# A change to a kernel

A Trainium2 kernel in Tile. Each change is traced through the code before it is run; then its result is given, and at the end why.

## The inputs

The reference program's inputs, by name, type and shape:

~~~text
x: float32 [12500, 128]
src: int32 [212500]
dst: int32 [212500]
edge_weight: float32 [212500]
L0_gnn_W1: float32 [128, 64]
L0_gnn_a_src1: float32 [64]
L0_gnn_a_dst1: float32 [64]
L0_gnn_b1: float32 [64]
L0_gnn_W2: float32 [64, 128]
L0_gnn_a_src2: float32 [128]
L0_gnn_a_dst2: float32 [128]
L0_gnn_b2: float32 [128]
L1_gnn_Wq: float32 [128, 128]
L1_gnn_bq: float32 [128]
L1_gnn_Wk: float32 [128, 128]
L1_gnn_bk: float32 [128]
L1_gnn_Wv: float32 [128, 128]
L1_gnn_bv: float32 [128]
L1_gnn_Wskip: float32 [128, 128]
L1_gnn_bskip: float32 [128]
L1_gnn_Wo: float32 [128, 128]
L1_gnn_bo: float32 [128]
L1_gnn_g1: float32 [128]
L1_gnn_b1: float32 [128]
L1_gnn_Wf1: float32 [128, 512]
L1_gnn_bf1: float32 [512]
L1_gnn_Wf2: float32 [512, 128]
L1_gnn_bf2: float32 [128]
L1_gnn_g2: float32 [128]
L1_gnn_b2: float32 [128]
L2_gnn_Wm: float32 [257, 128]
L2_gnn_bm: float32 [128]
L2_gnn_W1: float32 [256, 128]
L2_gnn_b1: float32 [128]
L2_gnn_W2: float32 [128, 128]
L2_gnn_b2: float32 [128]
~~~

## The kernel

This version passes the check below. Parts that the changes do not touch are left out, as marked.

~~~python
from contextlib import ExitStack
import concourse.bass as bass
import concourse.tile as tile
from concourse import mybir
from concourse.bass import ds
from concourse.masks import make_identity
from concourse._compat import with_exitstack
F32 = mybir.dt.float32
I32 = mybir.dt.int32
BF16 = mybir.dt.bfloat16
F8 = mybir.dt.float8e4
AF = mybir.ActivationFunctionType
ALU = mybir.AluOpType
AX = mybir.AxisListType
SPQ = mybir.EngineType.SP
ACTQ = mybir.EngineType.Activation
N = 12500
E = 212500
P = 128
T = (N + P - 1) // P
NP = T * P
LAST = N - (T - 1) * P
D = 128
HID = 64
H = 8
HD = D // H
FF = 512
CH = (E + P - 1) // P
U = 17
GS = 3
NG = (U + GS - 1) // GS
WB, WF = 3, 3
VW = U + WB + WF
EW = VW * P
RC = (CH + P - 1) // P
CP = RC * P
assert U * T >= CH
K = 16
SP_ = 125
SF = E // SP_
W = 340
NB = E // W
EP = max((U * (T - 1) + U + WF) * P + 1, CP * P)
D3 = 3 * D + 2
GT = 7
XW = D + H
HV = HD + 1
BIG = 1.0e30
FAR = 255.0
LN_EPS = 1e-5
SM_EPS = 1e-16
@with_exitstack
def gnn_kernel(ctx, tc, a, out):
    nc = tc.nc
    V, S, GP, PE, SY = nc.vector, nc.scalar, nc.gpsimd, nc.tensor, nc.sync
    PSUM = bass.MemoryType.PSUM
# ... lines 57 to 63 stand in the diff
    firsts_d = dram.tile([NB, 1], F32, name="firsts_d")
    list_d = dram.tile([T, 1], I32, name="list_d")
    gen_d = dram.tile([NP, XW], F32, name="gen_d")
    nf_d = dram.tile([5, P], BF16, name="nf_d")
    ww_d = dram.tile([3, D], BF16, name="ww_d")
    feat_d = dram.tile([T, 5, EW], BF16, name="feat_d")
    last_d = dram.tile([T, 5, EW], BF16, name="last_d")
    ewf_d = dram.tile([3, CP * P], BF16, name="ewf_d")
    first_d = dram.tile([1, (CP + 16) * P], BF16, name="first_d")
    xd = dram.tile([NP, D], F32, name="xd")
    x2d = dram.tile([NP, 2 * D], F32, name="x2d")
    st_d = dram.tile([T, P, VW * P], F8, name="st_d")
    se_d = dram.tile([T, P, VW * P], F8, name="se_d")
    t1 = dram.tile([NP, HID + 2], F32, name="t1")
# ... lines 78 to 82 left out
    ident = const.tile([P, P], F32, name="ident")
# ... lines 84 to 88 left out
    eps = const.tile([P, 1], F32, name="eps")
    V.memset(eps, LN_EPS)
    jslot_i = const.tile([P, K], I32, name="jslot_i")
    GP.iota(jslot_i, pattern=[[1, K]], base=0, channel_multiplier=0)
    jslot = const.tile([P, K], F32, name="jslot")
    V.tensor_copy(jslot, jslot_i)
    nid_i = const.tile([P, T], I32, name="nid_i")
    GP.iota(nid_i, pattern=[[P, T]], base=0, channel_multiplier=1)
    nid = const.tile([P, T], F32, name="nid")
    V.tensor_copy(nid, nid_i)
    AD = const.tile([P, T], F32, name="AD")
    MX = const.tile([P, T], F32, name="MX")
    RS = const.tile([P, T], F32, name="RS")
    NM = const.tile([P, T], F32, name="NM")
    IDX = const.tile([P, CP], I32, name="IDX")
    FIRST = const.tile([P, CP], BF16, name="FIRST")
    ADX = const.tile([P, T, 3, 2], BF16, name="ADX")
    FLAG = const.tile([P, T], I32, name="FLAG")
    LIST = const.tile([1, T], I32, name="LIST")
    NOV = const.tile([1, 1], I32, name="NOV")
    NCH = const.tile([1, T], I32, name="NCH")
    ROWG = const.tile([P, T], F32, name="ROWG")
    DEGG = const.tile([P, T], F32, name="DEGG")
# ... lines 112 to 117 stand in the diff
        di = ep.tile([SP_, SF], I32, name="di")
        ni = ep.tile([SP_, SF], I32, name="ni")
        si = ep.tile([SP_, SF], I32, name="si")
        SY.dma_start(di, flat(a["dst"]))
        SY.dma_start(si, flat(a["src"]))
        V.memset(ni[:, SF - 1:SF], N)
        SY.dma_start(ni[0:SP_ - 1, :],
                     a["dst"][1:1 + (SP_ - 1) * SF].rearrange("(p f) -> p f", f=SF))
        SY.dma_start(ni[SP_ - 1:SP_, 0:SF - 1],
                     a["dst"][(SP_ - 1) * SF + 1:E].rearrange("(p f) -> p f", p=1))
        df = ep.tile([SP_, SF], F32, name="df")
# ... lines 129 to 140 left out
        GP.iota(pad_i, pattern=[[1, EP - E]], base=4 * NP, channel_multiplier=0)
        pad2 = ep.tile([1, EP - E], F32, name="pad2")
        V.tensor_copy(pad2, pad_i)
        SY.dma_start(tail(dst_e), pad2)
        falls = ep.tile([SP_, SF], F32, name="falls")
        V.tensor_tensor(falls, ni, di, ALU.is_lt)
        nf = ep.tile([SP_, 1], F32, name="nf")
        V.tensor_reduce(nf, falls, AX.X, ALU.max)
        pf = psum([P, P], "mm", "pf")
        PE.matmul(pf[:1, :1], nf, ones[:SP_, :1], start=True, stop=True)
        unsorted = ep.tile([1, 1], I32, name="unsorted")
        V.tensor_copy(unsorted, pf[:1, :1])
# ... lines 153 to 273 stand in the diff
                        accum_out=nblk)
        blk = pool.tile([n, 1], F32, name=name + "bk")
        V.tensor_scalar(blk, nblk, -1.0, 0.0, op0=ALU.add, op1=ALU.max)
        blk_i = pool.tile([n, 1], I32, name=name + "bi")
        V.tensor_copy(blk_i, blk)
        db = pool.tile([n, W], F32, name=name + "db")
        GP.indirect_dma_start(out=db, out_offset=None, in_=blocks,
                              in_offset=bass.IndirectOffsetOnAxis(ap=blk_i[:, 0:1], axis=0))
        j2 = pool.tile([n, W], F32, name=name + "j2")
        within = pool.tile([n, 1], F32, name=name + "wi")
        V.tensor_scalar(j2, db, target, None, op0=ALU.is_lt, op1=ALU.add, accum_out=within)
# ... lines 285 to 418 stand in the diff
            V.tensor_copy(DEGG[:, ds(t, 1)], dg)
            pt = psum([P, P], "mm", "pt")
            PE.transpose(pt[:1, :], dg, ident)
            mxd = pp.tile([1, 1], F32, name="mxd")
            V.reduce_max(mxd, pt[:1, :], AX.X)
            mxi = pp.tile([1, 1], I32, name="mxi")
# ... lines 425 to 431 stand in the diff
    def norm(src, rs, nm):
        st = w_([P, V.BN_STATS_DIM], "st")
        V.bn_stats(st, src)
        mv = w_([P, V.BN_AGGR_DIM], "mv")
        V.bn_aggr(mv, st)
        yield
        S.activation(rs, mv[:, 1:2], AF.Sqrt, bias=eps)
        yield
        V.reciprocal(rs, rs)
        V.tensor_scalar(nm, mv[:, 0:1], rs, -1.0, op0=ALU.mult, op1=ALU.mult)
# ... lines 442 to 444 left out
        S.activation(h, x, AF.Relu, bias=NM[:, t:t + 1], scale=RS[:, t:t + 1])
        return h
    def pre(t, x):
        yield from norm(x, RS[:, t:t + 1], NM[:, t:t + 1])
        h = act_norm(t, x)
        yield
        return h
    def features(src, t, c=D):
# ... lines 453 to 459 left out
    def transposed(src, cols=D):
        pt = psum([P, 512], "mm", "pt")
        PE.transpose(pt[:cols, :P], src, ident)
        yield
        o = w_([P, P], "tp", bufs=4)
        S.copy(o[:cols, :], pt[:cols, :P])
        yield
        return o[:cols, :]
# ... lines 468 to 476 left out
    def rows(t):
        return slice(t * P, (t + 1) * P)
    def gat_begin(t, hT, wx, c, table):
        pm = psum([P, 512], "mm", "pm")
        PE.matmul(pm[:, :c + 2], hT, wx, start=True, stop=True)
        yield
        r = w_([P, D + 2], "gr")
        S.copy(r[:, :c], pm[:, :c])
        V.memset(r[:, c:c + 1], 1.0)
        V.tensor_copy(r[:, c + 1:c + 2], pm[:, c:c + 1])
        SY.dma_start(table[rows(t), :], r[:, :c + 2])
        am = w_([P, 2], "am")
        V.tensor_copy(am[:, 0:1], pm[:, c + 1:c + 2])
        e0 = w_([P, 1], "e0")
        V.tensor_add(e0, r[:, c + 1:c + 2], am[:, 0:1])
        V.scalar_tensor_tensor(am[:, 1:2], e0, 0.2, e0, op0=ALU.mult, op1=ALU.max)
        V.tensor_copy(AD[:, t:t + 1], am[:, 0:1])
        V.tensor_copy(MX[:, t:t + 1], am[:, 1:2])
        rest = w_([P, 2], "amr")
        V.tensor_copy(ADX[:, t, 0, :], am)
        V.tensor_tensor(rest, am, ADX[:, t, 0, :], ALU.subtract)
        V.tensor_copy(ADX[:, t, 1, :], rest)
        V.tensor_tensor(ADX[:, t, 2, :], rest, ADX[:, t, 1, :], ALU.subtract)
    def gat_end(r, c, bias):
        z = w_([P, 1], "z")
        V.tensor_scalar_add(z, r[:, c:c + 1], SM_EPS)
        V.reciprocal(z, z)
# ... lines 504 to 534 stand in the diff
        S.activation(o, o, AF.Relu)
        yield
        oT = yield from transposed(o, HID)
        yield from gat_begin(t, oT, w2x, D, t2)
    def after_gat2(t, r, x):
        o = gat_end(r, D, b02)
        xx = w_([P, 2 * D], "xx")
        V.tensor_add(xx[:, :D], x, o)
        V.tensor_add(xx[:, D:], xx[:, :D], bn2)
        SY.dma_start(x2d[rows(t), :], xx)
        yield
        hT = yield from transposed((yield from pre(t, xx[:, :D])))
        pm = psum([P, 512], "mm", "pm")
# ... lines 548 to 551 left out
        q, rest = pm[:, :D], w_([P, D], "rest")
# ... lines 553 to 576 left out
        pt = psum([P, 512], "mm", "pt")
# ... lines 578 to 580 left out
        hT = w_([P, 2 * P], "ha")
# ... lines 582 to 588 left out
        rs, nm = w_([P, 1], "rs"), w_([P, 1], "nm_")
        yield from norm(po, rs, nm)
        y = w_([P, D], "y")
        S.activation(y, po, AF.Identity, bias=nm, scale=rs)
        yield
        pt = psum([P, 512], "mm", "pt")
# ... lines 595 to 607 left out
        p2 = psum([P, 512], "mm", "p2")[:, :D]
        PE.matmul(p2, yT, ident, start=True, stop=False)
# ... lines 610 to 616 left out
        S.activation(u, p2, AF.Identity, bias=nm2, scale=rs2)
# ... lines 618 to 621 left out
        hT = yield from transposed((yield from pre(t, u)))
        pm = psum([P, 512], "mm", "pm")
# ... lines 624 to 630 left out
        hT = yield from transposed(act_norm(t, x))
        pm = psum([P, 512], "mm", "pm")
# ... lines 633 to 674 left out
    def listed(table, c, begin, chunk, wid, ew=False, dt=F32):
        with tc.tile_pool(name="loop", bufs=1) as lp, tc.tile_pool(name="edge", bufs=1) as ed:
# ... lines 677 to 814 left out
        acc, ew, ed = st["acc"][:, :D], st["ew"], st["ed"]
        for j in range(K):
            V.scalar_tensor_tensor(g[:, j, :], st["ww"], ew[:, j:j + 1], g[:, j, :],
                                   op0=ALU.mult, op1=ALU.add)
# ... lines 819 to 837 left out
                     saturate=False)
    def per_node(f, c, n):
        pm = by4("pm", "pm_st")
        PE.matmul(pm[:, :n, :].rearrange("p j e -> p (j e)"), NF, f[:, c * P:(c + n) * P],
                  start=True, stop=True)
        return pm
    def per_edge(f, c, n):
        pm = by4("pm", "pm_se")
        for j in range(n):
            PE.matmul(pm[:, j, :], f[:, (c + j) * P:(c + j + 1) * P], NF, start=True, stop=True)
# ... lines 848 to 853 stand in the diff
        banks = {}
        source, width = None, D
        made = True
        def __init__(self):
            self.rhs, self.gs, self.f, self.fa, self.x, self.n0 = {}, {}, {}, {}, {}, {}
            self.st, self.se = {}, {}
        def load(self, u):
            yield
        def load2(self, u):
            yield
# ... lines 864 to 932 left out
        def ends(self, t, post):
# ... lines 934 to 939 left out
            yield from post(t, r, self.x.pop(t, None))
        def listed_too(self, t, r):
            w = self.wids
            V.copy_predicated(r[:, :w], FLAG[:, t:t + 1].to_broadcast([P, w]), self.gt[:, :w])
        def summed(self, acc, w):
            pool = self.pool
            r3 = pool.tile([P, 2, XW], F32, name="r3")
            S.copy(r3[:, :, :w], acc[:, w:3 * w].rearrange("p (i c) -> p i c", i=2))
            yield
            r = pool.tile([P, XW], F32, name="r")
# ... lines 950 to 956 stand in the diff
                tc.tile_pool(name="ps_" + name, bufs=1, space=PSUM) as pp, tc.manual_schedule():
            ps_now, w.pool, w.table, w.wid, w.dt, w.wids = (pp, w.banks), pool, table, wid, dt, wids
            cal = {}
            def at(r, rank, g):
                cal.setdefault(r, []).append((rank, g))
            for u in range(T):
                r0 = u * RU
                at(r0 - RU, 0, w.load(u))
                at(r0 + RU - 4, 0, w.load2(u))
                for i, _ in enumerate(groups_of(u)):
                    at(r0 - RU + i * RG, 0, w.gather(u, i))
                    at(r0 + i * RG, 5, w.e1(u, i))
                    if w.e2_at is not None:
                        at(r0 + w.e2_at[i], 4, w.e2(u, i))
                if w.chain_at is not None:
                    at(r0 + w.chain_at, 3, w.chain(u))
                n = len(w.batches(u))
                rt = r0 + w.tile_at
                at(rt - RU, 0, w.tile_load(u))
                at(rt, 0, w.x_load(u))
# ... lines 977 to 982 stand in the diff
                live.sort(key=lambda g: g[0])
                live = [g for g in live if next(g[1], live) is not live]
                r += 1
    def nodes_of(pool, u):
        f = pool.tile([5, EW], BF16, name="fe", bufs=2)
        SY.dma_start(f[:, :U * P], feat_d[u, :, WB * P:(WB + U) * P])
        if u > 0:
            SY.dma_start(f[:, U * P:(U + WF) * P], feat_d[u - 1, :, (WB + U) * P:])
        if u + 1 < T:
            SY.dma_start(f[:, (U + WF) * P:], feat_d[u + 1, :, :WB * P])
        return f
    def spread(u, f, sts, c, n, each):
# ... lines 995 to 997 left out
        lo = max(c, U - WB)
        if u + 1 < T and lo < c + n:
            todo.append((u + 1, lo, U + WF + lo - (U - WB), c + n - lo))
        pm = {}
        lag = 0 if f is None else 2
        for i in range(len(todo) + lag):
            if i >= lag:
                t, c0, at, m = todo[i - lag]
# ... lines 1006 to 1008 left out
            if lag and 1 <= i <= len(todo):
                _, _, at, m = todo[i - 1]
# ... lines 1011 to 1068 left out
        pb = pb[:, :k * r].rearrange("p (s r) -> p s r", s=k)
# ... lines 1070 to 1089 left out
        def load(self, u):
            if self.made:
                self.f[u] = None
                self.st[u] = self.node_hots(u)
            else:
                self.f[u] = nodes_of(self.pool, u)
            yield
# ... lines 1097 to 1120 left out
                am = self.am[u] = pool.tile([P, U, 2], F32, name="am", bufs=3)
# ... lines 1122 to 1146 left out
            lo = self.lo[u] = pool.tile([P, U, 2], F32, name="lo")
# ... lines 1148 to 1181 left out
        bufs, source, width = 17, x2d, 2 * D
# ... lines 1183 to 1190 left out
        def load(self, u):
            self.st[u] = self.node_hots(u)
            for t in (u, u + 1):
                if t < T and t not in self.q:
                    self.q[t] = self.pool.tile([P, 3 * D], BF16, name="q", bufs=5)
                    SY.dma_start(self.q[t], tq[rows(t), :])
            yield
# ... lines 1198 to 1252 left out
    class maximum(Pass):
        feats, bufs, source, made, keep = last_d, 14, xd, False, False
# ... lines 1255 to 1259 left out
        def load(self, u):
            pool = self.pool
            e0, n = u * U * P, chunks_of(u) * P
            w = self.w[u] = pool.tile([9, U * P], BF16, name="w", bufs=3)
            for i in range(3):
                SY.dma_start(w[3 * i:3 * i + 3, :n], ewf_d[:, e0:e0 + n])
            n0 = self.n0[u] = pool.tile([P, U * P], BF16, name="n0", bufs=3)
            SY.dma_start(n0[:, :n], first_d[0, P + e0:P + e0 + n].partition_broadcast(P))
            yield
        def e1(self, u, i):
# ... lines 1270 to 1285 left out
            pt = by4("x", "pt_f")
# ... lines 1287 to 1299 left out
            return r
    class total(maximum):
        bufs, made = 24, True
        tile_at = 10
        banks = {"acc": 2, "mm": 2}
        def load(self, u):
            yield
        def e1(self, u, i):
            c0, m = groups_of(u)[i]
            for j in range(m):
# ... lines 1310 to 1316 stand in the diff
    edge_pass("attn", tkv, D + XW, F32, XW, attn(), after_attn)
    with tc.tile_pool(name="wwp", bufs=1) as wp:
        ww = wp.tile([P, D], F32, name="ww")
        SY.dma_start(ww, a["L2_gnn_Wm"][2 * D, :].partition_broadcast(P))
        def with_ww(g, mk, ng, st):
            st["ww"] = ww
            max_chunk(g, mk, ng, st)
        plain_listed(ts_, 3 * D, -BIG, True, with_ww)
    edge_pass("max", ts_, 3 * D, BF16, D + 1, maximum(), after_max)
    plain_listed(th, D3, 0.0, False, sum_chunk)
    edge_pass("sum", th, D3, BF16, D + 1, total(), after_sum)
def sort_edges(tc, a, dram, psum, ident, tri, src_e, ew_e, dst_e):
    nc = tc.nc
    V, S, G, PE, SY = nc.vector, nc.scalar, nc.gpsimd, nc.tensor, nc.sync
    B = SP_
# ... lines 1332 to 1334 left out
    def at(ix):
        return bass.IndirectOffsetOnAxis(ap=ix[:, 0:1], axis=0)
    def col(ap, e, n):
        return ap[ds(e, n)].rearrange("(p o) -> p o", o=1)
    with tc.tile_pool(name="sort", bufs=1) as sp:
        low = sp.tile([B, B], F32, name="low")
        V.memset(low, 1.0)
        G.affine_select(out=low, in_=low, compare_op=ALU.is_gt, fill=0.0, base=0,
                        pattern=[[-1, B]], channel_multiplier=1)
# ... lines 1344 to 1353 left out
            same = sp.tile([B, B], F32, name="same")
# ... lines 1355 to 1360 left out
            c0 = sp.tile([B, 1], F32, name="c0")
# ... lines 1362 to 1372 left out
        cnt = sp.tile([P, T], F32, name="cnt")
        SY.dma_start(cnt, cnt_d.rearrange("(p t) o -> p (t o)", p=P))
        run = sp.tile([P, T], F32, name="run")
        V.tensor_tensor_scan(run, cnt, zero, 0.0, op0=ALU.add, op1=ALU.add)
        pt = psum([P, P], "mm", "pt")
# ... lines 1378 to 1383 left out
        V.tensor_tensor_scan(runs, tots, zrow, 0.0, op0=ALU.add, op1=ALU.add)
        V.tensor_sub(runs, runs, tots)
        pb = psum([P, P], "mm", "pb")
        PE.transpose(pb[:, :1], runs, ident[:1, :1])
        base = sp.tile([P, 1], F32, name="base")
        V.tensor_copy(base, pb[:, :1])
        V.tensor_sub(run, run, cnt)
        V.tensor_scalar(run, run, base, None, op0=ALU.add)
# ... lines 1392 to 1437 left out
~~~

## The check

Each version is built for the chip and then run in the instruction-level simulator with its race detector on. The run must end, and the outputs must be finite and agree with the reference within bounds. A version can fail by a data race, a semaphore race, a deadlock, NaN or inf, wrong values, a read of memory that it has not written, or a refusal by the build. The simulator fills memory that was never written with NaN and refuses most reads of bytes that still belong to an earlier tile. Tile gives a tile its slot at its first write; tiles of one tag take their slots in the order in which the code first writes them, while other ready work may be reordered; a deadlock over slots is found when the kernel is built.

## Change 1, to the kernel above

~~~diff
--- before.py
+++ after.py
@@ -57,7 +57,7 @@
     dram = ctx.enter_context(tc.tile_pool(name="dram", bufs=1, space=bass.MemoryType.DRAM))
     const = ctx.enter_context(tc.tile_pool(name="const", bufs=1))
     psp = tc.tile_pool(name="ps", bufs=2, space=PSUM)
-    ps_now = psp.__enter__(), {"mm": 2, "b": 3}
+    ps_now = psp.__enter__(), {"mm": 2, "b": 2, "t": 2, "h": 2}
     src_e = dram.tile([EP, 1], F32, name="src_e")
     ew_e = dram.tile([EP, 1], F32, name="ew_e")
     dst_e = dram.tile([EP, 1], F32, name="dst_e")
@@ -112,6 +112,65 @@
     def psum(shape, tag, name):
         pool, banks = ps_now
         return pool.tile(shape, F32, tag=tag, name=name, bufs=banks[tag])
+    def load(name, shape, src):
+        w = const.tile(shape, F32, name="w_" + name)
+        S.dma_start(w, src)
+        return w
+    def mat(name):
+        return load(name, list(a[name].shape), a[name])
+    def line(ap):
+        return ap.rearrange("(o n) -> o n", o=1)
+    def col(name):
+        return load(name, [P, 1], a[name].rearrange("(p o) -> p o", o=1))
+    def row(name):
+        n = a[name].shape[0]
+        return load(name, [P, n], a[name].partition_broadcast(P))
+    w1x = const.tile([P, HID + 2], F32, name="w1x")
+    w2x = const.tile([HID, D + 2], F32, name="w2x")
+    avs = {}
+    for wx, cols, n in ((w1x, HID, "1"), (w2x, D, "2")):
+        S.dma_start(wx[:, :cols], a["L0_gnn_W" + n])
+        avs[n] = const.tile([cols, 2], F32, name="av" + n)
+        for i, c in enumerate(("src", "dst")):
+            S.dma_start(avs[n][:, i:i + 1],
+                        a[f"L0_gnn_a_{c}{n}"].rearrange("(p o) -> p o", o=1))
+    xpool = tc.tile_pool(name="xin", bufs=1)
+    xp = xpool.__enter__()
+    xs_in = []
+    for t0 in range(0, T, GT):
+        x = xp.tile([P, GT, D], F32, name=f"x{t0}")
+        n = min(GT, T - 1 - t0)
+        S.dma_start(x[:, :n, :],
+                    a["x"][t0 * P:(t0 + n) * P, :].rearrange("(t p) c -> p t c", p=P))
+        if n < GT:
+            V.memset(x[:, n, :], 0.0)
+            S.dma_start(x[:LAST, n, :], a["x"][(T - 1) * P:N, :])
+        xs_in.append(x)
+    wqkv = const.tile([P, 3 * D], F32, name="wqkv")
+    bqkv = const.tile([1, 3 * D], F32, name="bqkv")
+    for i, c in enumerate("qkv"):
+        S.dma_start(wqkv[:, i * D:(i + 1) * D], a["L1_gnn_W" + c])
+        S.dma_start(bqkv[:, i * D:(i + 1) * D], line(a["L1_gnn_b" + c]))
+    b01, b02 = row("L0_gnn_b1"), row("L0_gnn_b2")
+    wskip, wo = mat("L1_gnn_Wskip"), mat("L1_gnn_Wo")
+    wf1 = mat("L1_gnn_Wf1")
+    wf2 = load("wf2", [P, FF // P, D], a["L1_gnn_Wf2"].rearrange("(k p) c -> p k c", p=P))
+    bskip = col("L1_gnn_bskip")
+    bf1 = load("bf1", [P, FF // P], a["L1_gnn_bf1"].rearrange("(k p) -> p k", p=P))
+    bo = load("bo", [1, D], line(a["L1_gnn_bo"]))
+    bf2 = load("bf2", [1, D], line(a["L1_gnn_bf2"]))
+    g1, bn1, g2, bn2 = col("L1_gnn_g1"), col("L1_gnn_b1"), row("L1_gnn_g2"), row("L1_gnn_b2")
+    wres = const.tile([P, D], F32, name="wres")
+    bres = const.tile([1, D], F32, name="bres")
+    wd = load("wd", [P, D], a["L2_gnn_Wm"][0:D, :])
+    ws = load("ws", [P, D], a["L2_gnn_Wm"][D:2 * D, :])
+    bm = row("L2_gnn_bm")
+    wa = load("wa", [P, D], a["L2_gnn_W1"][0:D, :])
+    wb = load("wb", [P, D], a["L2_gnn_W1"][D:2 * D, :])
+    bh = load("bh", [P, 1], a["L2_gnn_b1"].rearrange("(p o) -> p o", o=1))
+    wu, bu = mat("L2_gnn_W2"), row("L2_gnn_b2")
+    wwr = const.tile([1, D], F32, name="wwr")
+    S.dma_start(wwr, a["L2_gnn_Wm"][2 * D:2 * D + 1, :])
     with tc.tile_pool(name="edges", bufs=1) as ep:
         flat = lambda ap: ap.rearrange("(p f) -> p f", p=SP_)
         dflat = lambda t: t[0:E, :].rearrange("(p f) o -> p (f o)", p=SP_)
@@ -153,121 +212,28 @@
         r_unsorted = nc.values_load(unsorted[0:1, 0:1], min_val=0, max_val=SP_)
     with tc.If(r_unsorted > 0):
         sort_edges(tc, a, dram, psum, ident, None, src_e, ew_e, dst_e)
-    def load(name, shape, src):
-        w = const.tile(shape, F32, name="w_" + name)
-        SY.dma_start(w, src)
-        return w
-    def mat(name):
-        return load(name, list(a[name].shape), a[name])
-    def line(ap):
-        return ap.rearrange("(o n) -> o n", o=1)
-    def col(name):
-        return load(name, [P, 1], a[name].rearrange("(p o) -> p o", o=1))
-    def row(name):
-        n = a[name].shape[0]
-        return load(name, [P, n], a[name].partition_broadcast(P))
-    w1x = const.tile([P, HID + 2], F32, name="w1x")
-    w2x = const.tile([HID, D + 2], F32, name="w2x")
-    SY.dma_start(w1x[:, :HID], a["L0_gnn_W1"])
-    SY.dma_start(w2x[:, :D], a["L0_gnn_W2"])
-    wqkv = const.tile([P, 3 * D], F32, name="wqkv")
-    bqkv = const.tile([1, 3 * D], F32, name="bqkv")
-    for i, c in enumerate("qkv"):
-        SY.dma_start(wqkv[:, i * D:(i + 1) * D], a["L1_gnn_W" + c])
-        SY.dma_start(bqkv[:, i * D:(i + 1) * D], line(a["L1_gnn_b" + c]))
-    S.mul(wqkv[:, :D], wqkv[:, :D], float(HD) ** -0.5)
-    S.mul(bqkv[:, :D], bqkv[:, :D], float(HD) ** -0.5)
-    b01, b02 = row("L0_gnn_b1"), row("L0_gnn_b2")
-    wskip, wo = mat("L1_gnn_Wskip"), mat("L1_gnn_Wo")
-    wf1 = mat("L1_gnn_Wf1")
-    wf2 = load("wf2", [P, FF // P, D], a["L1_gnn_Wf2"].rearrange("(k p) c -> p k c", p=P))
-    bskip = col("L1_gnn_bskip")
-    bf1 = load("bf1", [P, FF // P], a["L1_gnn_bf1"].rearrange("(k p) -> p k", p=P))
-    bo = load("bo", [1, D], line(a["L1_gnn_bo"]))
-    bf2 = load("bf2", [1, D], line(a["L1_gnn_bf2"]))
-    g1, bn1, g2, bn2 = col("L1_gnn_g1"), col("L1_gnn_b1"), row("L1_gnn_g2"), row("L1_gnn_b2")
-    wres = const.tile([P, D], F32, name="wres")
-    bres = const.tile([1, D], F32, name="bres")
-    wd = load("wd", [P, D], a["L2_gnn_Wm"][0:D, :])
-    ws = load("ws", [P, D], a["L2_gnn_Wm"][D:2 * D, :])
-    bm = row("L2_gnn_bm")
-    wa = load("wa", [P, D], a["L2_gnn_W1"][0:D, :])
-    wb = load("wb", [P, D], a["L2_gnn_W1"][D:2 * D, :])
-    bh = load("bh", [P, 1], a["L2_gnn_b1"].rearrange("(p o) -> p o", o=1))
-    wu, bu = mat("L2_gnn_W2"), row("L2_gnn_b2")
-    with tc.tile_pool(name="fold", bufs=1) as fp:
-        pt = psum([P, P], "mm", "pt")
-        PE.transpose(pt, wskip, ident)
-        wt = fp.tile([P, D], F32, name="wst")
-        V.tensor_copy(wt, pt)
-        pv = psum([P, P], "mm", "pv")
-        PE.matmul(pv, wt, wo, start=True, stop=True)
-        V.tensor_add(wres, pv, ident)
-        pv = psum([P, P], "mm", "pv")
-        PE.matmul(pv[:1, :], bskip, wo, start=True, stop=True)
-        V.tensor_add(bres, pv[:1, :], bo)
-        for wx, rows_, cols, n in ((w1x, P, HID, "1"), (w2x, HID, D, "2")):
-            av = fp.tile([cols, 2], F32, name="av" + n)
-            SY.dma_start(av[:, 0:1], a["L0_gnn_a_src" + n].rearrange("(p o) -> p o", o=1))
-            SY.dma_start(av[:, 1:2], a["L0_gnn_a_dst" + n].rearrange("(p o) -> p o", o=1))
-            pt = psum([P, P], "mm", "pt")
-            PE.transpose(pt[:cols, :rows_], wx[:, :cols], ident[:rows_, :rows_])
-            wt = fp.tile([cols, rows_], F32, name="wt" + n)
-            V.tensor_copy(wt, pt[:cols, :rows_])
-            pv = psum([P, P], "mm", "pv")
-            PE.matmul(pv[:rows_, :2], wt, av, start=True, stop=True)
-            V.tensor_copy(wx[:, cols:cols + 2], pv[:rows_, :2])
     def three(pool, x, shape, name):
-        parts, rest = [], x
+        parts = []
         for i in range(3):
             b = pool.tile(shape, BF16, name=f"{name}b{i}")
-            V.tensor_copy(b, rest)
+            S.copy(b, x)
             parts.append(b)
             if i < 2:
-                nxt = pool.tile(shape, F32, name=f"{name}r{i}")
-                V.tensor_tensor(nxt, rest, b, ALU.subtract)
-                rest = nxt
+                V.tensor_tensor(x, x, b, ALU.subtract)
         return parts
     def square(pool, x, shape, name):
-        i = pool.tile(shape, I32, name=name + "i")
+        i = x
         V.tensor_tensor(i, x, x, ALU.mult)
-        parts = []
-        for j, m in enumerate((0xFF00, 0xFF)):
-            k = pool.tile(shape, I32, name=f"{name}k", bufs=1)
-            V.tensor_scalar(k, i, m, None, op0=ALU.bitwise_and)
-            b = pool.tile(shape, BF16, name=f"{name}b{j}")
-            V.tensor_copy(b, k)
-            parts.append(b)
-        return parts
-    NF = const.tile([5, P], BF16, name="NF")
-    WW = const.tile([9, D], BF16, name="WW")
-    with tc.tile_pool(name="rows", bufs=1) as rp:
-        ni_ = rp.tile([1, P], I32, name="ni_")
-        GP.iota(ni_, pattern=[[1, P]], base=0, channel_multiplier=0)
-        n_ = rp.tile([1, P], F32, name="n_")
-        V.tensor_copy(n_, ni_)
-        hi, lo = square(rp, n_, [1, P], "n2")
-        m2 = rp.tile([1, P], BF16, name="m2")
-        V.tensor_scalar_mul(m2, n_, -2.0)
-        o1 = rp.tile([1, P], BF16, name="o1")
-        V.memset(o1, 1.0)
-        for k, x in enumerate((hi, lo, m2, o1, o1)):
-            SY.dma_start(nf_d[k:k + 1, :], x)
-        SY.dma_start(NF, nf_d)
-        wwr = rp.tile([1, D], F32, name="wwr")
-        SY.dma_start(wwr, a["L2_gnn_Wm"][2 * D:2 * D + 1, :])
-        for i, x in enumerate(three(rp, wwr, [1, D], "ww")):
-            SY.dma_start(ww_d[i:i + 1, :], x)
-        for i in range(3):
-            SY.dma_start(WW[3 * i:3 * i + 3, :],
-                         ww_d[i:i + 1, :].rearrange("o c -> (o c)").partition_broadcast(3))
-        z = rp.tile([P, 7 * XW], F32, name="zeros")
-        V.memset(z, 0.0)
-        gz = gen_d.rearrange("(p t) c -> p (t c)", p=P)
-        for k in range(T // 7):
-            SY.dma_start(gz[:, k * 7 * XW:(k + 1) * 7 * XW], z)
+        yield
+        hi = pool.tile(shape, BF16, name=name + "hi")
+        S.copy(hi, i)
+        yield
+        lo = pool.tile(shape, BF16, name=name + "lo")
+        V.tensor_tensor(lo, i, hi, ALU.subtract)
+        yield
+        return hi, lo
     blocks = dst_e[0:E, :].rearrange("(b w) o -> b (w o)", w=W)
-    def lower(pool, target, n, name):
+    def lower(pool, first, target, n, name):
         j1 = pool.tile([n, NB], F32, name=name + "j1")
         nblk = pool.tile([n, 1], F32, name=name + "nb")
         V.tensor_scalar(j1, first[:n, :], target, None, op0=ALU.is_lt, op1=ALU.add,
@@ -285,134 +251,259 @@
         r = pool.tile([n, 1], F32, name=name + "rw")
         V.scalar_tensor_tensor(r, blk, float(W), within, op0=ALU.mult, op1=ALU.add)
         return r
-    fpool = tc.tile_pool(name="firsts", bufs=1)
-    first = fpool.__enter__().tile([P, NB], F32, name="first")
-    with tc.tile_pool(name="csr", bufs=1) as cp:
-        db = cp.tile([SP_, SF], F32, name="db")
-        SY.dma_start(db, dst_e[0:E, :].rearrange("(p f) o -> p (f o)", p=SP_))
-        fb = cp.tile([SP_, SF // W], F32, name="fb")
-        V.tensor_copy(fb, db.rearrange("p (b w) -> p b w", w=W)[:, :, 0])
-        SY.dma_start(firsts_d.rearrange("(p b) o -> p (b o)", p=SP_), fb)
-        SY.dma_start(first, firsts_d.rearrange("b o -> (b o)").partition_broadcast(P))
-        T1 = T + 1
-        tn_i = cp.tile([P, 1], I32, name="tn_i")
+    NF = const.tile([5, P], BF16, name="NF")
+    WW = const.tile([9, D], BF16, name="WW")
+    def chunks(out, x, on):
+        o = out.rearrange("p (r b) -> p r b", b=RC)
+        for b0 in range(0, RC, 4):
+            n = min(4, RC - b0)
+            px = psum([P, 4, P], "b", "px")
+            for b in range(n):
+                PE.transpose(px[:, b, :], x[:, (b0 + b) * P:(b0 + b + 1) * P], ident)
+            yield
+            on(o[:, :, b0:b0 + n].rearrange("p r b -> p b r"), px[:, :n, :])
+    def small_rows(rp):
+        ni_ = rp.tile([1, P], I32, name="ni_")
+        GP.iota(ni_, pattern=[[1, P]], base=0, channel_multiplier=0)
+        n_ = rp.tile([1, P], F32, name="n_")
+        V.tensor_copy(n_, ni_)
+        m2 = rp.tile([1, P], BF16, name="m2")
+        V.tensor_scalar_mul(m2, n_, -2.0)
+        hi, lo = yield from square(rp, n_, [1, P], "n2")
+        o1 = rp.tile([1, P], BF16, name="o1")
+        V.memset(o1, 1.0)
+        for k, x in enumerate((hi, lo, m2, o1, o1)):
+            SY.dma_start(nf_d[k:k + 1, :], x)
+        SY.dma_start(NF, nf_d)
+        for i, x in enumerate(three(rp, wwr, [1, D], "ww")):
+            SY.dma_start(ww_d[i:i + 1, :], x)
+        for i in range(3):
+            SY.dma_start(WW[3 * i:3 * i + 3, :],
+                         ww_d[i:i + 1, :].rearrange("o c -> (o c)").partition_broadcast(3))
+    def prepared(wp):
+        flat = lambda d: d[0:CP * P, :].rearrange("(p f) o -> p (f o)", p=P)
+        rd_ = wp.tile([T, EW + 2], F32, name="raw_d")
+        V.memset(rd_[0:1, :WB * P + 1], -1.0)
+        SY.dma_start(rd_[0:1, WB * P + 1:],
+                     dst_e[0:EW + 1 - WB * P, :].rearrange("(p f) o -> p (f o)", p=1))
+        at1 = dst_e[(U - WB) * P - 1:(U - WB) * P, :]
+        SY.dma_start(rd_[1:, :], bass.AP(at1.tensor, at1.offset, [[U * P, T - 1], [1, EW + 2]]))
+        sd = wp.tile([P, RC * P], F32, name="sd")
+        SY.dma_start(sd, flat(src_e))
+        dd = wp.tile([P, RC * P + 1], F32, name="dd")
+        V.memset(dd[0:1, 0:1], -1.0)
+        SY.dma_start(dd[0:1, 1:], dst_e[0:RC * P, :].rearrange("(p f) o -> p (f o)", p=1))
+        before = dst_e[RC * P - 1:RC * P, :]
+        SY.dma_start(dd[1:, :], bass.AP(before.tensor, before.offset,
+                                        [[RC * P, P - 1], [1, RC * P + 1]]))
+        ed_ = wp.tile([P, RC * P], F32, name="ed_")
+        SY.dma_start(ed_, flat(ew_e))
+        zb = wp.tile([1, 15 * P], BF16, name="zb")
+        V.memset(zb, 0.0)
+        SY.dma_start(first_d[:, 0:P], zb[:, :P])
+        SY.dma_start(first_d[:, (CP + 1) * P:], zb)
+        z = wp.tile([P, 7 * XW], F32, name="zeros")
+        GP.memset(z, 0.0)
+        gz = gen_d.rearrange("(p t) c -> p (t c)", p=P)
+        for k in range(T // 7):
+            SY.dma_start(gz[:, k * 7 * XW:(k + 1) * 7 * XW], z)
+        tn_i = wp.tile([P, 1], I32, name="tn_i")
         GP.iota(tn_i, pattern=[[0, 1]], base=0, channel_multiplier=P)
-        tn = cp.tile([P, 1], F32, name="tn")
+        tid = wp.tile([T, 1], I32, name="tid")
+        GP.iota(tid, pattern=[[0, 1]], base=0, channel_multiplier=1)
+        none = wp.tile([1, T], I32, name="none")
+        GP.memset(none, 0)
+        SY.dma_start(list_d.rearrange("(p t) c -> p (t c)", p=1), none)
+        o1 = wp.tile([T, EW], BF16, name="o1")
+        GP.memset(o1, 1.0)
+        for k in (0, 1):
+            SY.dma_start(feat_d[:, k, :], o1)
+        yield
+        tn = wp.tile([P, 1], F32, name="tn")
         V.tensor_copy(tn, tn_i)
-        rowc = lower(cp, tn[:T1, :], T1, "lt")
-        p1 = psum([P, P], "mm", "p1")
-        PE.transpose(p1[:1, :T1], rowc, ident[:T1, :T1])
-        rowr = cp.tile([1, T1], F32, name="rowr")
-        V.tensor_copy(rowr, p1[:1, :T1])
-        with tc.tile_pool(name="csr_e", bufs=1) as wp:
-            def chunks(out, x):
-                o = out.rearrange("p (r b) -> p r b", b=RC)
-                for b0 in range(0, RC, 4):
-                    n = min(4, RC - b0)
-                    px = psum([P, 4, P], "b", "px")
-                    for b in range(n):
-                        PE.transpose(px[:, b, :], x[:, (b0 + b) * P:(b0 + b + 1) * P], ident)
-                    V.tensor_copy(o[:, :, b0:b0 + n].rearrange("p r b -> p b r"), px[:, :n, :])
-            flat = lambda d: d[0:CP * P, :].rearrange("(p f) o -> p (f o)", p=P)
-            sd = wp.tile([P, RC * P], F32, name="sd")
-            SY.dma_start(sd, flat(src_e))
-            dd = wp.tile([P, RC * P + 1], F32, name="dd")
-            V.memset(dd[0:1, 0:1], -1.0)
-            SY.dma_start(dd[0:1, 1:], dst_e[0:RC * P, :].rearrange("(p f) o -> p (f o)", p=1))
-            before = dst_e[RC * P - 1:RC * P, :]
-            SY.dma_start(dd[1:, :], bass.AP(before.tensor, before.offset,
-                                            [[RC * P, P - 1], [1, RC * P + 1]]))
-            ed_ = wp.tile([P, RC * P], F32, name="ed_")
-            SY.dma_start(ed_, flat(ew_e))
-            chunks(IDX, sd)
-            ch = wp.tile([P, RC * P], F32, name="ch")
-            V.tensor_tensor(ch, dd[:, 1:], dd[:, :RC * P], ALU.not_equal)
-            chunks(FIRST, ch)
-            m = wp.tile([P, RC * P], BF16, name="m")
-            V.tensor_scalar_mul(m, ch, -BIG)
-            SY.dma_start(first_d[0, P:(CP + 1) * P].rearrange("(p f) -> p f", p=P), m)
-            zb = wp.tile([1, 15 * P], BF16, name="zb")
-            V.memset(zb, 0.0)
-            SY.dma_start(first_d[:, 0:P], zb[:, :P])
-            SY.dma_start(first_d[:, (CP + 1) * P:], zb)
-            for i, x in enumerate(three(wp, ed_, [P, RC * P], "ew")):
-                SY.dma_start(ewf_d[i].rearrange("(p f) -> p f", p=P), x)
-        long_ = cp.tile([T, 1], F32, name="long_")
-        cnt = cp.tile([T, 1], F32, name="cnt")
-        tn1 = cp.tile([P, 1], F32, name="tn1")
+        tn1 = wp.tile([P, 1], F32, name="tn1")
         V.tensor_scalar_mul(tn1, tn, -1.0)
-        with tc.tile_pool(name="csr_d", bufs=1) as dp:
-            rd_ = dp.tile([T, EW + 1], F32, name="raw_d")
-            V.memset(rd_[0:1, :WB * P], -1.0)
-            SY.dma_start(rd_[0:1, WB * P:],
-                         dst_e[0:EW + 1 - WB * P, :].rearrange("(p f) o -> p (f o)", p=1))
-            at1 = dst_e[(U - WB) * P:(U - WB) * P + 1, :]
-            SY.dma_start(rd_[1:, :], bass.AP(at1.tensor, at1.offset, [[U * P, T - 1], [1, EW + 1]]))
-            o1 = dp.tile([T, EW], BF16, name="o1")
-            V.tensor_tensor(o1[:, P:], rd_[:, P:EW], rd_[:, :EW - P], ALU.is_equal)
-            V.memset(o1[0:1, :(WB + 1) * P], 0.0)
-            V.tensor_reduce(long_, o1[:, P:], AX.X, ALU.max)
-            lst = dp.tile([T, EW], F32, name="lst")
-            V.tensor_tensor(lst, rd_[:, 1:], rd_[:, :EW], ALU.not_equal)
-            dl = dp.tile([T, EW], F32, name="dl")
-            V.tensor_scalar(dl, rd_[:, :EW], tn1[:T, :], FAR, op0=ALU.add, op1=ALU.min)
-            V.tensor_scalar_max(dl, dl, -1.0)
-            below = dp.tile([T, 1], F32, name="below")
-            V.tensor_scalar(o1, dl, -0.5, None, op0=ALU.is_lt, op1=ALU.add, accum_out=below)
-            V.tensor_scalar(o1, dl, P - 0.5, None, op0=ALU.is_lt, op1=ALU.add, accum_out=cnt)
-            V.tensor_sub(cnt, cnt, below)
-            V.memset(o1, 1.0)
-            for o in (feat_d, last_d):
-                hi, lo = square(dp, dl, [T, EW], "q")
-                xb = dp.tile([T, EW], BF16, name="xb")
-                V.tensor_copy(xb, dl)
-                for k, y in enumerate((o1, o1, xb, hi, lo)):
-                    SY.dma_start(o[:, k, :], y)
-                if o is feat_d:
-                    V.scalar_tensor_tensor(dl, dl, -FAR, lst, op0=ALU.add, op1=ALU.mult)
-                    V.tensor_scalar_add(dl, dl, FAR)
+        tn2 = wp.tile([P, 1], F32, name="tn2")
+        V.tensor_scalar_add(tn2, tn, float(P))
+        yield
+        w = rd_[:, 1:EW + 1]
+        eq = wp.tile([T, EW], BF16, name="eq")
+        V.tensor_tensor(eq[:, P:], w[:, P:], w[:, :EW - P], ALU.is_equal)
+        V.memset(eq[0:1, :(WB + 1) * P], 0.0)
+        yield
+        long_ = wp.tile([T, 1], F32, name="long_")
+        V.tensor_reduce(long_, eq[:, P:], AX.X, ALU.max)
+        yield
+        f = wp.tile([T, 2], F32, name="f")
+        V.tensor_scalar(f[:, 0:1], rd_[:, 0:1], tn[:T, :], long_, op0=ALU.is_ge, op1=ALU.max)
+        V.tensor_scalar(f[:, 1:2], rd_[:, EW + 1:], tn2[:T, :], f[:, 0:1], op0=ALU.is_lt,
+                        op1=ALU.max)
+        yield
         p2 = psum([P, P], "mm", "p2")
-        PE.transpose(p2[:1, :T], long_, ident[:T, :T])
-        flag = cp.tile([1, T], F32, name="flag")
-        V.tensor_tensor(flag, rowr[:, 1:T1], rowr[:, 0:T], ALU.subtract)
-        p4 = psum([P, P], "mm", "p4")
-        PE.transpose(p4[:1, :T], cnt, ident[:T, :T])
-        V.tensor_tensor(flag, flag, p4[:1, :T], ALU.not_equal)
-        V.tensor_tensor(flag, flag, p2[:1, :T], ALU.max)
+        PE.transpose(p2[:1, :T], f[:, 1:2], ident[:T, :T])
+        yield
+        flag = wp.tile([1, T], F32, name="flag")
+        V.tensor_copy(flag, p2[:1, :T])
+        zr = wp.tile([1, T], F32, name="zr")
+        V.memset(zr, 0.0)
+        ord_ = wp.tile([1, T], F32, name="ord_")
+        V.tensor_tensor_scan(ord_, flag, zr, 0.0, op0=ALU.add, op1=ALU.add)
+        V.tensor_copy(NOV, ord_[:, T - 1:T])
+        at = wp.tile([1, T], F32, name="at")
+        V.scalar_tensor_tensor(at, flag, -float(2 * T), ord_, op0=ALU.mult, op1=ALU.add)
+        V.tensor_scalar_add(at, at, float(2 * T - 1))
+        yield
         pfl = psum([P, P], "mm", "pfl")
         PE.matmul(pfl[:, :T], ones[0:1, :], flag, start=True, stop=True)
-        V.tensor_copy(FLAG, pfl[:, :T])
-        zr = cp.tile([1, T], F32, name="zr")
-        V.memset(zr, 0.0)
-        ord_ = cp.tile([1, T], F32, name="ord_")
-        V.tensor_tensor_scan(ord_, flag, zr, 0.0, op0=ALU.add, op1=ALU.add)
-        V.tensor_copy(NOV, ord_[:, T - 1:T])
-        at = cp.tile([1, T], F32, name="at")
-        V.scalar_tensor_tensor(at, flag, -float(2 * T), ord_, op0=ALU.mult, op1=ALU.add)
-        V.tensor_scalar_add(at, at, float(2 * T - 1))
         p3 = psum([P, P], "mm", "p3")
         PE.transpose(p3[:T, 0:1], at, ident[0:1, 0:1])
-        at_i = cp.tile([T, 1], I32, name="at_i")
+        yield
+        V.tensor_copy(FLAG, pfl[:, :T])
+        at_i = wp.tile([T, 1], I32, name="at_i")
         V.tensor_copy(at_i, p3[:T, 0:1])
-        tid = cp.tile([T, 1], I32, name="tid")
-        GP.iota(tid, pattern=[[0, 1]], base=0, channel_multiplier=1)
-        none = cp.tile([1, T], I32, name="none")
-        V.memset(none, 0)
-        SY.dma_start(list_d.rearrange("(p t) c -> p (t c)", p=1), none)
         GP.indirect_dma_start(out=list_d, in_=tid, in_offset=None,
                               out_offset=bass.IndirectOffsetOnAxis(ap=at_i[:, 0:1], axis=0),
                               bounds_check=T - 1, oob_is_err=False)
         SY.dma_start(LIST, list_d.rearrange("(p t) c -> p (t c)", p=1))
+        yield
+        yield from chunks(IDX, sd, V.tensor_copy)
+        ch = wp.tile([P, RC * P], F32, name="ch")
+        V.tensor_tensor(ch, dd[:, 1:], dd[:, :RC * P], ALU.not_equal)
+        yield
+        yield from chunks(FIRST, ch, S.copy)
+        m = wp.tile([P, RC * P], BF16, name="m")
+        S.mul(m, ch, -BIG)
+        SY.dma_start(first_d[0, P:(CP + 1) * P].rearrange("(p f) -> p f", p=P), m)
+        yield
+        dl = w
+        V.tensor_scalar(dl, w, tn1[:T, :], FAR, op0=ALU.add, op1=ALU.min)
+        V.tensor_scalar_max(dl, dl, -1.0)
+        yield
+        xb = wp.tile([T, EW], BF16, name="xb")
+        S.copy(xb, dl)
+        SY.dma_start(feat_d[:, 2, :], xb)
+        hi, lo = yield from square(wp, dl, [T, EW], "q")
+        for k, y in ((3, hi), (4, lo)):
+            SY.dma_start(feat_d[:, k, :], y)
+        yield
+        for i, x in enumerate(three(wp, ed_, [P, RC * P], "ew")):
+            SY.dma_start(ewf_d[i].rearrange("(p f) -> p f", p=P), x)
+            yield
+    AM = const.tile([P, T, 2], F32, name="AM")
+    def before_gat1(dp, t0, x):
+        at = slice(t0, t0 + GT)
+        st = dp.tile([P, GT, V.BN_STATS_DIM], F32, name="st")
+        for j in range(GT):
+            V.bn_stats(st[:, j, :], x[:, j, :])
+        yield
+        mv = dp.tile([P, GT, V.BN_AGGR_DIM], F32, name="mv")
+        for j in range(GT):
+            V.bn_aggr(mv[:, j, :], st[:, j, :])
+        yield
+        rs = RS[:, at]
+        S.activation(rs, mv[:, :, 1], AF.Sqrt, bias=eps)
+        yield
+        V.reciprocal(rs, rs)
+        V.scalar_tensor_tensor(NM[:, at], mv[:, :, 0], -1.0, rs, op0=ALU.mult, op1=ALU.mult)
+        yield
+        pm = psum([P, 512], "h", "pm")[:, :GT * (HID + 2)].rearrange("p (t c) -> p t c", t=GT)
+        for j0, n in ((0, 4), (4, GT - 4)):
+            h = dp.tile([P, 4, D], F32, name="h")
+            for j in range(n):
+                t = t0 + j0 + j
+                S.activation(h[:, j, :], x[:, j0 + j, :], AF.Relu, bias=NM[:, t:t + 1],
+                             scale=RS[:, t:t + 1])
+            yield
+            pt = psum([P, 4, P], "t", "pt")
+            for j in range(n):
+                PE.transpose(pt[:, j, :], h[:, j, :], ident)
+            yield
+            hT = dp.tile([P, 4, P], F32, name="hT")
+            (V.tensor_copy if j0 else S.copy)(hT[:, :n, :], pt[:, :n, :])
+            yield
+            for j in range(n):
+                PE.matmul(pm[:, j0 + j, :], hT[:, j, :], w1x, start=True, stop=True)
+            yield
+        r = dp.tile([P, GT, HID + 2], F32, name="r")
+        V.memset(r[:, :, HID:HID + 1], 1.0)
+        S.copy(r[:, :, :HID], pm[:, :, :HID])
+        V.tensor_copy(AM[:, at, :], pm[:, :, HID:])
+        yield
+        V.tensor_copy(r[:, :, HID + 1:], AM[:, at, 0:1])
+        SY.dma_start(t1[t0 * P:(t0 + GT) * P, :].rearrange("(t p) c -> p t c", p=P), r)
+        yield
+    def logits_of_loops(dp):
+        V.tensor_copy(AD, AM[:, :, 1])
+        e0 = dp.tile([P, T], F32, name="e0")
+        V.tensor_add(e0, AM[:, :, 0], AD)
+        V.scalar_tensor_tensor(MX, e0, 0.2, e0, op0=ALU.mult, op1=ALU.max)
+        am = dp.tile([P, T, 2], F32, name="am")
+        V.tensor_copy(am[:, :, 0], AD)
+        V.tensor_copy(am[:, :, 1], MX)
+        for i in range(3):
+            V.tensor_copy(ADX[:, :, i, :], am)
+            if i < 2:
+                V.tensor_tensor(am, am, ADX[:, :, i, :], ALU.subtract)
+    def run(gens, width, also=None, start=0):
+        gens, live, more, turn = iter(gens), [], True, 0
+        while more or live or also is not None:
+            while more and len(live) < width:
+                g = next(gens, None)
+                more = g is not None
+                if more:
+                    live.append(g)
+            live = [g for g in live if next(g, live) is not live]
+            if also is not None and turn >= start and next(also, live) is live:
+                also = None
+            turn += 1
+    with tc.manual_schedule(), tc.tile_pool(name="prepared", bufs=1) as wp, \
+            tc.tile_pool(name="before", bufs=3) as dp:
+        late = prepared(wp)
+        next(late)
+        S.mul(wqkv[:, :D], wqkv[:, :D], float(HD) ** -0.5)
+        S.mul(bqkv[:, :D], bqkv[:, :D], float(HD) ** -0.5)
+        with tc.tile_pool(name="fold", bufs=1) as fp:
+            for wx, rows_, cols, n in ((w1x, P, HID, "1"), (w2x, HID, D, "2")):
+                pt = psum([P, P], "mm", "pt")
+                PE.transpose(pt[:cols, :rows_], wx[:, :cols], ident[:rows_, :rows_])
+                wt = fp.tile([cols, rows_], F32, name="wt" + n)
+                V.tensor_copy(wt, pt[:cols, :rows_])
+                pv = psum([P, P], "mm", "pv")
+                PE.matmul(pv[:rows_, :2], wt, avs[n], start=True, stop=True)
+                V.tensor_copy(wx[:, cols:cols + 2], pv[:rows_, :2])
+            pt = psum([P, P], "mm", "pt")
+            PE.transpose(pt, wskip, ident)
+            wt = fp.tile([P, D], F32, name="wst")
+            V.tensor_copy(wt, pt)
+            pv = psum([P, P], "mm", "pv")
+            PE.matmul(pv, wt, wo, start=True, stop=True)
+            V.tensor_add(wres, pv, ident)
+            pv = psum([P, P], "mm", "pv")
+            PE.matmul(pv[:1, :], bskip, wo, start=True, stop=True)
+            V.tensor_add(bres, pv[:1, :], bo)
+        def others():
+            yield from late
+            yield from small_rows(wp)
+        run((before_gat1(dp, i * GT, x) for i, x in enumerate(xs_in)), 3, others(), 6)
+        logits_of_loops(dp)
+    xpool.__exit__(None, None, None)
     with tc.tile_pool(name="prep", bufs=1) as pp:
         n_over = nc.values_load(NOV[0:1, 0:1], min_val=0, max_val=T)
         with tc.For_i(0, n_over) as i:
             t = nc.values_load(LIST[0:1, ds(i, 1)], min_val=0, max_val=T - 1)
+            db = pp.tile([SP_, SF], F32, name="db")
+            SY.dma_start(db, dst_e[0:E, :].rearrange("(p f) o -> p (f o)", p=SP_))
+            fb = pp.tile([SP_, SF // W], F32, name="fb")
+            V.tensor_copy(fb, db.rearrange("p (b w) -> p b w", w=W)[:, :, 0])
+            SY.dma_start(firsts_d.rearrange("(p b) o -> p (b o)", p=SP_), fb)
+            first = pp.tile([P, NB], F32, name="first")
+            SY.dma_start(first, firsts_d.rearrange("b o -> (b o)").partition_broadcast(P))
             tg = pp.tile([P, 1], F32, name="tg")
             V.tensor_copy(tg, nid[:, ds(t, 1)])
-            r0 = lower(pp, tg, P, "pa")
+            r0 = lower(pp, first, tg, P, "pa")
             tg1 = pp.tile([P, 1], F32, name="tg1")
             V.tensor_scalar_add(tg1, tg, 1.0)
-            r1 = lower(pp, tg1, P, "pb")
+            r1 = lower(pp, first, tg1, P, "pb")
             dg = pp.tile([P, 1], F32, name="dg")
             V.tensor_sub(dg, r1, r0)
             V.tensor_copy(ROWG[:, ds(t, 1)], r0)
@@ -425,7 +516,6 @@
             V.tensor_scalar_add(mxi, mxd, float(K - 1))
             V.tensor_scalar(NCH[0:1, ds(i, 1)], mxi, K.bit_length() - 1, None,
                             op0=ALU.arith_shift_right)
-    fpool.__exit__(None, None, None)
     work = ctx.enter_context(tc.tile_pool(name="work", bufs=2))
     def w_(shape, name, bufs=None):
         return work.tile(shape, F32, name=name, bufs=bufs)
@@ -504,31 +594,6 @@
         o = w_([P, D], "go")
         V.scalar_tensor_tensor(o[:, :c], r[:, :c], z, bias, op0=ALU.mult, op1=ALU.add)
         return o[:, :c]
-    def run(gens, width):
-        gens, live, more = iter(gens), [], True
-        while more or live:
-            while more and len(live) < width:
-                g = next(gens, None)
-                more = g is not None
-                if more:
-                    live.append(g)
-            live = [g for g in live if next(g, live) is not live]
-    def before_gat1(t, x):
-        hT = yield from transposed((yield from pre(t, x)))
-        yield from gat_begin(t, hT, w1x, HID, t1)
-    def before_gat1s():
-        with tc.tile_pool(name="xin", bufs=3) as xp:
-            for t0 in range(0, T, GT):
-                x = xp.tile([P, GT, D], F32, name="xg")
-                n = min(GT, T - 1 - t0)
-                SY.dma_start(x[:, :n, :],
-                             a["x"][t0 * P:(t0 + n) * P, :].rearrange("(t p) c -> p t c", p=P))
-                if n < GT:
-                    V.memset(x[:, n, :], 0.0)
-                    SY.dma_start(x[:LAST, n, :], a["x"][(T - 1) * P:N, :])
-                for j in range(GT):
-                    yield before_gat1(t0 + j, x[:, j, :])
-    run(before_gat1s(), 2)
     psp.__exit__(None, None, None)
     def after_gat1(t, r, x):
         o = gat_end(r, HID, b01)
@@ -848,6 +913,48 @@
         return pm
     RG = 4
     RU = RG * NG
+    def last_rows(pool):
+        tn_i = pool.tile([T, 1], I32, name="tn_i", bufs=1)
+        V.tensor_scalar(tn_i, nid_i[:T, 0:1], -P, None, op0=ALU.mult)
+        tn1 = pool.tile([T, 1], F32, name="tn1", bufs=1)
+        V.tensor_copy(tn1, tn_i)
+        yield
+        n = 4 * P
+        o1 = pool.tile([T, n], BF16, name="lo1", bufs=1)
+        V.memset(o1, 1.0)
+        for c0 in range(0, EW, n):
+            n = min(n, EW - c0)
+            rd_ = pool.tile([T, 4 * P + 1], F32, name="lrd")
+            k = max(0, WB * P - c0)
+            if k:
+                V.memset(rd_[0:1, :k], -1.0)
+            if k < n + 1:
+                e0 = c0 + k - WB * P
+                SY.dma_start(rd_[0:1, k:n + 1],
+                             dst_e[e0:e0 + n + 1 - k, :].rearrange("(p f) o -> p (f o)", p=1))
+            at1 = dst_e[(U - WB) * P + c0:(U - WB) * P + c0 + 1, :]
+            SY.dma_start(rd_[1:, :n + 1],
+                         bass.AP(at1.tensor, at1.offset, [[U * P, T - 1], [1, n + 1]]))
+            for i in range(4):
+                yield
+            lst = pool.tile([T, 4 * P], F32, name="lst")[:, :n]
+            V.tensor_tensor(lst, rd_[:, 1:n + 1], rd_[:, :n], ALU.not_equal)
+            yield
+            dl = pool.tile([T, 4 * P], F32, name="ldl")[:, :n]
+            V.tensor_scalar(dl, rd_[:, :n], tn1, FAR, op0=ALU.add, op1=ALU.min)
+            yield
+            V.tensor_scalar(dl, dl, -1.0, -FAR, op0=ALU.max, op1=ALU.add)
+            yield
+            V.tensor_tensor(dl, dl, lst, ALU.mult)
+            yield
+            V.tensor_scalar_add(dl, dl, FAR)
+            yield
+            xb = pool.tile([T, 4 * P], BF16, name="lxb")[:, :n]
+            S.copy(xb, dl)
+            hi, lo = yield from square(pool, dl, [T, n], f"lq{n}")
+            for k, y in enumerate((o1[:, :n], o1[:, :n], xb, hi, lo)):
+                SY.dma_start(last_d[:, k, c0:c0 + n], y)
+            yield
     class Pass:
         feats, bufs = feat_d, 18
         chain_at, e2_at, tile_at = None, None, None
@@ -950,7 +1057,7 @@
             V.tensor_add(r[:, :w], acc[:, :w], r3[:, 0, :w])
             V.tensor_add(r[:, :w], r[:, :w], r3[:, 1, :w])
             return r
-    def edge_pass(name, table, wid, dt, wids, work_of, post):
+    def edge_pass(name, table, wid, dt, wids, work_of, post, extra=()):
         nonlocal ps_now
         w = work_of
         with tc.tile_pool(name=name, bufs=2) as pool, \
@@ -977,6 +1084,8 @@
                 for b in range(n):
                     at(rt + RU - 9 - 3 * (n - 1 - b), 2, w.batch(u, b, n))
                 at(rt + RU - 4, 1, w.ends(u, post))
+            for g in extra:
+                at(0, 1, g(pool))
             live, r = [], min(cal)
             while live or cal:
                 live += cal.pop(r, [])
@@ -1310,7 +1419,7 @@
                 self.rhs[u * U + c0 + j] = self.gs[u, i], j
             yield
     gat_listed(t1, HID)
-    edge_pass("gat1", t1, HID + 2, F32, HID + 1, gat(HID), after_gat1)
+    edge_pass("gat1", t1, HID + 2, F32, HID + 1, gat(HID), after_gat1, [last_rows])
     gat_listed(t2, D)
     edge_pass("gat2", t2, D + 2, F32, D + 1, gat(D, a["x"]), after_gat2)
     attn_listed()
~~~

### Trace

1. Hunks in order.
   - PSUM tags become `{"mm": 2, "b": 2, "t": 2, "h": 2}`.
   - Weights, `avs` and 14 `xs_in` tiles are loaded at the top on the `S` queue.
   - `three` and `square` work in place, and `square` becomes a generator.
   - `lower` takes `first`.
   - `prepared`, `small_rows`, `before_gat1`, `logits_of_loops` and a new `run` replace the csr, fold, rows and xin code, inside `tc.manual_schedule()`.
   - The `prep` loop rebuilds `first`.
   - `last_rows` fills `last_d` inside the gat1 `edge_pass`.

2. PSUM total. Tags hold 2+2+2+2 = 8 banks, the whole of a partition. The largest tiles are `[P, 512]` and `[P, 4, P]` in F32, 2 KiB each. `pm` uses 7·66 = 462 columns, so it stays in one bank. The tags fit.

3. SBUF during the new block, in bytes per partition.
   - Printed const tiles: about 35,500.
   - `xin`: 14 · 7·128·4 = 50,176.
   - `prepared`: `rd_` 11,808, `sd` 6,656, `dd` 6,688, `ed_` 6,656, `zb` 3,840, `z` 3,808, `o1` and `eq` 11,776, `ch` 6,656, `m` 3,328, `xb`, `hi` and `lo` 17,664, the three `ewb` 9,984. With the small tiles and `small_rows` this is about 93,800.
   - `before`: 3 · (192+64+2,048+2,048+1,856+416+800) = 22,272.
   - `fold`: 1,280.

   The sum is near 203,000. The Trainium skill's SBUF page gives about 208 KiB usable, 212,992. Left-out const lines 84 to 88 add an unknown amount, and the margin is near 10,000, so no failure shows here.

4. Window indices. EP = (17·97+20)·128+1 = 213,633. The `rd_` rows start at 14·128−1 = 1,791, and the last ends at 1,791 + 96·2,176 + 2,946 = 213,633, exactly EP. Row 0 copies 2,946−385 = 2,561 elements from `EW + 1 - WB * P` = 2,561. Both ends close.

5. Overflow flags. Is a window that cuts a tile's edges still caught? `f[:, 0:1]` tests whether the edge before the window has dst ≥ u·128, joined with `long_`. `f[:, 1:2]` tests whether the edge after it is below u·128+128, joined with `f[:, 0:1]`. For u = 0 the cell before is −1, so it is not flagged. Padding begins at 4·NP, so the last tile is not flagged by it. The replacement is sound.

6. In-place arithmetic. `dl` lies in [−1, 255], so the square is at most 65,025. BF16 keeps 8 significant bits, spacing at most 256, so the remainder is an integer of at most 128, which BF16 holds. `xb` is copied from `dl` before `square` overwrites it, and `f` has read the `rd_` edges earlier. `m2` is made from `n_` before `square`. `three` consumes `wwr` and `ed_`, and no printed later line reads either. Values hold.

7. `last_rows`. For c0 = 0, k = 384 and the row-0 DMA moves 129 elements into columns 384 to 512. For c0 = 512, k = 0 and e0 = 128. For c0 = 2,560, n = 384 and the last row ends at 1,792+2,560+208,896+385 = 213,633. `(dl - FAR) * lst + FAR` matches the removed formula. `last_d` is complete when the gat1 loop `while live or cal` drains, and the printed reader is `class maximum`, later. This closes.

8. Logits. `wx` gains columns src, dst, so `AM[:, :, 0]` is src and `AM[:, :, 1]` is dst. `AD` takes index 1 and `r[:, :, HID + 1:]` takes index 0, as `gat_begin` does. These agree.

9. Slots in `run(..., 3, others(), 6)`. At turn 0 the inner `while` admits three generators A, B, C, and each is advanced once per turn, so they march in lockstep. Segments of `before_gat1`: turns 0 to 3 are statistics, turn 4 activates the first `h`, turn 5 transposes, turn 6 copies `hT`, turn 7 runs the first four matmuls into `pm`, turn 8 activates the second `h`, turn 9 transposes, turn 10 copies, turn 11 runs matmuls for `j0 = 4`, and turn 12 reads `pm` with `S.copy(r[:, :, :HID], pm[:, :, :HID])` and `V.tensor_copy(AM[:, at, :], pm[:, :, HID:])`.

10. Tag "t" has 2 slots for three generators. At turn 5 A and B take both and C's transposes wait for A's `hT` copy, at turn 6 on `S`. That copy needs only A's transposes, earlier on PE. No cycle arises if engines merely keep their own order.

11. Tag "h" also has 2 slots, and a slot is taken at the first write, so at turn 7. A's matmul takes slot 0 and B's takes slot 1. C's first matmul needs one of the two back. A's slot is released only after its readers at turn 12. Those readers need A's matmuls of turn 11, which need A's transposes of turn 9. Both stand behind C's turn 7 matmul in the PE code order. B's slot has the same chain. Thus C waits for A, and A's remaining PE work waits behind C.

12. Could A's second half go ahead of C's blocked matmul? The block is inside `with tc.manual_schedule(), ...`, the form `edge_pass` uses while ordering emission by turn and rank. If the code order is kept on PE, nothing passes C. The Trainium skill's TensorE page says its queue reorders only LDWEIGHTS, while MATMULs start and complete in program order, so hardware would not break the cycle either. If other ready work were moved forward, A2's transposes need an `h` and a "t" slot, both free by then, and `hT` slot A1 is released by turn 7, so A would finish and C proceed. The cycle therefore rests on the order being kept, which the name and the hand-made interleaving indicate. The definition of `manual_schedule` is not printed.

13. Other tags. `h`, `hT` and `r` in `dp` have 3 slots for three generators, and each second use follows the release of its own first use. `pfl` and `p3` use the two "mm" banks and are read at the next step. Name `o1` occurs in both `prepared` and `small_rows` in one pool with one slot, but the first is finished once its two `feat_d` DMAs end. None of these adds a cycle.

14. Weighing. Indices, values, space and DRAM order close on the printed lines. The one finding is `pm` of tag "h": three lockstep generators each hold a bank across two PE halves, with two banks. Under the kept order this is certain from the first trio and is met at the build, before any data is computed. The remaining chance of passing is that the scheduler lets A's second half overtake. The forecast is a deadlock over PSUM slots.

Verdict before the run: it deadlocks (chance of passing: 35 in 100).

### Result

The version deadlocked.

~~~text
DeadlockException: Deadlock detected!
Tile pm_532 (needed by I-573, InstMatmult from kernel.py::425) is waiting for a slot of tag 'h' of pool 'ps' (bufs=2); all of that tag's slots are held by pm_520, pm_526.
If the tiles on a line above must be live at the same time, raise bufs= for their tag or give some of them another tag.
  line 1543, in kernel: with tile.TileContext(nc) as tc:
~~~

## Trying a fix

Step 11 found this: `pm_520` and `pm_526` are A's and B's tiles of tag 'h' (bufs=2), and I-573, C's first matmul, needs `pm_532`. Width 3 needs three 'h' banks; the new tag 't' can give one, since its copies follow without later PE work.

~~~diff
--- before.py
+++ after.py
@@ -59,4 +59,5 @@
     psp = tc.tile_pool(name="ps", bufs=2, space=PSUM)
     ps_now = psp.__enter__(), {"mm": 2, "b": 2, "t": 2, "h": 2}
+    ps_now[1].update(t=1, h=3)
     src_e = dram.tile([EP, 1], F32, name="src_e")
     ew_e = dram.tile([EP, 1], F32, name="ew_e")
~~~

Each of three generators now has its own `pm` bank, and the next trio starts after the last reads. The total stays 2+2+1+3 = 8 banks. With one 't' bank, B's transposes wait for A's `hT` copy and C's for B's; each copy needs only its own transposes, so no cycle forms. What could still fail is a fault hidden by the build error: the tight SBUF total, the left-out lines, or a race in the new code. Chance of passing: 80 in 100.

The patched version passed the check.

The run confirms the cycle over tag `h` is gone and that nothing behind it fails; the patched version was not run on a chip. The patch cures the fault and keeps the width of 3. It gives up the second `t` bank, so one generator's transposes can no longer overlap another's copy to `hT`. Passing 2 for the 3 in the call of `run` would by the same count also remove the cycle, but it gives up the third generator, and it was not run.

## Why change 1 failed

A tag needs as many slots as there are tiles between first write and last use, when the work that frees a slot, or work that it depends on, is held behind the next first write on an engine that keeps its order. Here the reads that free `pm` are on `S` and `V`, and the matmuls that they need are on PE. This follows from slots being given at the first write and from PE keeping its code order; that `tc.manual_schedule()` keeps it is inferred.

Before the change `run` filled up to a width of 2, and `gat_begin` wrote `pm` with one matmul and read it in the next segment.

On a chip. The build stops while the instructions are being ordered, so no program exists and nothing reaches a chip.

The trace in hindsight. Step 11 decided it, on the turn table of step 9. The recounts agree: 462 columns for `pm`, and the `rd_` and `last_rows` windows both ending at 213,633.

Step 12 rested on a guess, marked as such, that `manual_schedule` keeps the PE order, since its definition is not printed; the message fits that reading. Step 3 left const lines open, and the patched version, which keeps those tiles, settles that they fit. No second fault showed.

To carry over. When generators are interleaved in a fixed order, count how many can hold a slot of one tag between first write and last use, and check whether the work that frees it, or anything that work depends on, is held behind the next first write on any engine that keeps its order.
